# A change to a kernel

A Trainium2 kernel in raw Bass. Each change is traced through the code before it is run; then its result is given, and at the end why.

## The inputs

From the reference program:

~~~python
kernel_name = 'mk_gps_d2_gnn_r16_e8c618'
~~~

The reference program's inputs, by name, type and shape:

~~~text
x: float32 [3125, 256]
src: int32 [100000]
dst: int32 [100000]
edge_type_64: int32 [100000]
edge_weight: float32 [100000]
edge_weight_n2: float32 [100000]
L0_gnn_query_emb: float32 [256]
L0_gnn_Wq: float32 [256, 256]
L0_gnn_bq: float32 [256]
L0_gnn_Wk: float32 [256, 256]
L0_gnn_bk: float32 [256]
L0_gnn_Wv: float32 [256, 256]
L0_gnn_bv: float32 [256]
L0_gnn_rel_w: float32 [64, 64]
L0_gnn_Wo: float32 [256, 256]
L0_gnn_bo: float32 [256]
L0_gnn_gamma: float32 [256]
L0_gnn_beta: float32 [256]
L0_mix_Wq: float32 [4, 256, 256]
L0_mix_Wk: float32 [4, 256, 256]
L0_mix_Wv: float32 [4, 256, 256]
L0_mix_Wo: float32 [4, 256, 256]
L0_mix_bo: float32 [4, 256]
L0_mix_ln1_g: float32 [4, 256]
L0_mix_ln1_b: float32 [4, 256]
L0_mix_W1: float32 [4, 256, 1024]
L0_mix_b1: float32 [4, 1024]
L0_mix_W2: float32 [4, 1024, 256]
L0_mix_b2: float32 [4, 256]
L0_mix_ln2_g: float32 [4, 256]
L0_mix_ln2_b: float32 [4, 256]
L0_ffn_gate_w: float32 [256, 16]
L0_ffn_gate_b: float32 [16]
L0_ffn_w1: float32 [16, 256, 512]
L0_ffn_w2: float32 [16, 256, 512]
L0_ffn_w3: float32 [16, 512, 256]
L1_gnn_gamma: float32 [256]
L1_gnn_beta: float32 [256]
L1_gnn_W_in: float32 [256, 256]
L1_gnn_b_in: float32 [256]
L1_gnn_W_out: float32 [256, 256]
L1_gnn_b_out: float32 [256]
L1_gnn_W_x2i: float32 [512, 512]
L1_gnn_b_x2i: float32 [512]
L1_gnn_W_h2h: float32 [256, 512]
L1_mix_Wqkv: float32 [1536, 256]
L1_mix_Wout: float32 [256, 512]
L1_mix_bout: float32 [256]
L1_ffn_attention_mask: float32 [8, 1, 1, 256]
L1_ffn_wr: float32 [256, 1]
L1_ffn_br: float32 [1]
L1_ffn_w1: float32 [256, 1024]
L1_ffn_b1: float32 [1024]
L1_ffn_w2: float32 [1024, 256]
L1_ffn_b2: float32 [256]
~~~

## The kernel

This version passes the check below. Parts that the changes do not touch are left out, as marked.

~~~python
import struct
import concourse.bass as bass
from concourse import mybir
from contextlib import ExitStack
F32 = mybir.dt.float32
BF16 = mybir.dt.bfloat16
I32 = mybir.dt.int32
ALU = mybir.AluOpType
ACT = mybir.ActivationFunctionType
AX = mybir.AxisListType
ds = bass.ds
N = 3125
D = 256
P = 128
NT = -(-N // P)
TAIL = N - (NT - 1) * P
NU = 4
E = 100000
EP = 125
EC = E // EP
# ... lines 21 to 30 left out
FILL = 16
# ... lines 32 to 38 left out
NP = NT * P
# ... lines 40 to 44 left out
NX, HX, PICK = 16, 512, 2
XT = (PICK * N + NX * (P - 1)) // P
# ... lines 47 to 62 left out
class LinAtt:
# ... lines 64 to 68 left out
        sb = lambda name, shape, dt=F32: k.sb(c, "l_" + name, shape, dt)
# ... lines 70 to 75 left out
        self.row, self.rowT = sb("row", [P, D]), sb("rowT", [P, 2, P])
# ... lines 77 to 105 left out
    def on_dve(self, dve, T, q, u):
        LH, heads = self.LH, self.heads
        wide = lambda x: x.unsqueeze(2).to_broadcast([P, LH, self.LD])
# ... lines 109 to 165 left out
    def finish_dve(self, dve):
        chunks = lambda x: x.rearrange("p (c n) -> p c n", c=2)
        dve.wait_ge(self.s_bd, 1)
        dve.tensor_tensor(self.CD[:, :, :], self.DOT[:, :].rearrange("p (c n) -> p c n", c=self.LC),
                          self.bd[:, :].unsqueeze(1).to_broadcast([P, self.LC, P]), ALU.mult).then_inc(self.s_cd, 1)
# ... lines 171 to 176 left out
        dve.tensor_scalar(self.M2[:, :, :], chunks(self.pt[:, :]), 1.0 / N, None, ALU.mult)
# ... lines 178 to 193 left out
class Kernel:
    def __init__(self, nc, a):
        self.nc, self.a = nc, a
        self.ctx = ExitStack()
        self.sems, self.live = None, []
    def sb(self, ctx, name, shape, dt=F32):
        return ctx.enter_context(self.nc.sbuf_tensor(name, shape, dt))
    def pb(self, ctx, name, shape, dt=F32):
        return ctx.enter_context(self.nc.psum_tensor(name, shape, dt))
    def sem(self, name):
        s = self.sems.enter_context(self.nc.semaphore(name))
        self.live.append(s)
        return s
    def soft_sems(self, name, n):
        return [self.ctx.enter_context(self.nc.semaphore(f"{name}{i}")) for i in range(n)]
    def stage(self, build, *args):
        with ExitStack() as self.sems:
            self.live = []
            build(*args)
            with self.nc.Block() as block:
                @block.gpsimd
                def _(pool):
                    for s in self.live:
                        pool.sem_clear(s)
    def dram(self, name, shape, dt=F32):
        return self.nc.dram_tensor(name, shape, dt, kind="Internal").ap()
    def constants(self):
        nc, c = self.nc, self.ctx
        self.identf = identf = self.sb(c, "identf", [P, P])
        self.identb = identb = self.sb(c, "identb", [P, P], BF16)
        self.ones = ones = self.sb(c, "ones", [P, P])
        self.lower = lower = self.sb(c, "lower", [P, P])
        self.iota_t = iota_t = self.sb(c, "iota_t", [P, P])
        self.eps = eps = self.sb(c, "eps", [P, 1])
        self.zeros = self.sb(c, "zeros", [P, P])
        scratch = ExitStack()
        iota_i = self.sb(scratch, "iota_i", [P, P], I32)
        c_set, c_io = self.sem("c_set"), self.sem("c_io")
        with scratch, nc.Block() as block:
            @block.gpsimd
            def _(pool):
                pool.iota(iota_i[:, :], pattern=[[1, P]], base=0, channel_multiplier=0).then_inc(c_io, 1)
                pool.memset(identf[:, :], 0.0)
                pool.memset(ones[:, :], 1.0)
                pool.memset(eps[:, :], EPS)
                pool.drain()
                pool.affine_select(out=identf[:, :], in_=identf[:, :], compare_op=ALU.not_equal, fill=1.0,
                                   base=0, pattern=[[-1, P]], channel_multiplier=1).then_inc(c_set, 1)
                pool.affine_select(out=lower[:, :], in_=ones[:, :], compare_op=ALU.is_gt, fill=0.0,
                                   base=0, pattern=[[1, P]], channel_multiplier=-1)
            @block.vector
            def _(dve):
                dve.wait_ge(c_io, 1)
                dve.tensor_copy(iota_t[:, :], iota_i[:, :])
                dve.wait_ge(c_set, 1)
                dve.tensor_copy(identb[:, :], identf[:, :])
                dve.memset(self.zeros[:, :], 0.0)
    def finish_stats(self, dve, st, mean, var, n):
        dve.tensor_tensor(mean, st[:, 0:n, 1], st[:, 0:n, 4], ALU.subtract)
        dve.tensor_tensor(var, st[:, 0:n, 2], st[:, 0:n, 5], ALU.add)
        dve.drain()
        dve.tensor_tensor(mean, mean, mean, ALU.mult)
        dve.tensor_scalar(var, var, 1.0 / D, None, ALU.mult)
        dve.drain()
        dve.scalar_tensor_tensor(out=var, in0=mean, scalar=0.25, in1=var, op0=ALU.mult, op1=ALU.add)
        dve.drain()
        dve.tensor_tensor(mean, st[:, 0:n, 1], st[:, 0:n, 4], ALU.add)
        dve.drain()
        return dve.tensor_scalar(mean, mean, 0.5, None, ALU.mult)
    def split3(self, dve, parts, x, rest):
        dve.tensor_copy(parts[0], x)
        dve.drain()
        dve.tensor_tensor(rest, x, parts[0], ALU.subtract)
        dve.drain()
        dve.tensor_copy(parts[1], rest)
        dve.drain()
        dve.tensor_tensor(parts[2], rest, parts[1], ALU.subtract)
    def open_up(self):
        nc, a, XN, RES = self.nc, self.a, self.XN, self.RES
        n = self.sem
        x_in, x_st, x_sd, x_xn, x_set, z_tail = (n(f"x_{x}") for x in ("in", "st", "sd", "xn", "set", "z"))
        s_in, s_pin, s_io, s_cp, s_ior = (n(f"q_{x}") for x in ("in", "pin", "io", "cp", "ior"))
# ... lines 276 to 283 stand in the diff
            X, st = sb("x", [P, NT, D]), sb("stats", [P, NT, 6])
            mean, var, rstd, sq = sb("mean", [P, NT]), sb("var", [P, NT]), sb("rstd", [P, NT]), sb("sq", [P, NT])
            WT, WR = sb("wt", [EP, 2, EC]), sb("wr", [EP, 2, EC])
            CF, CROW = self.CELL, sb("crow", [P, 2, 4 * P])
            DI, SI, TI = sb("di", [P, SW], I32), sb("si", [P, SW], I32), sb("ti", [P, SW], I32)
# ... lines 289 to 297 stand in the diff
            pp = self.pb(c, "q_pp", [P, SW])
            ph, pm = self.pb(c, "q_ph", [P, 512]), self.pb(c, "q_pm", [P, 512])
            parts = [self.REC[:, :, 0:6].rearrange("p e (w j) -> p w e j", j=3)[:, :, :, j] for j in range(3)]
            with nc.Block() as block:
                @block.sync
                def _(sp):
                    sp.wait_ge(z_tail, 1)
                    sp.dma_start(X[:, 0:NT - 1, :], a["x"][0:(NT - 1) * P, :].rearrange("(t p) d -> p t d", p=P)).then_inc(x_in, 16)
                    sp.dma_start(X[0:TAIL, NT - 1, :], a["x"][(NT - 1) * P:N, :]).then_inc(x_in, 16)
                    sp.wait_ge(x_set, 1)
                    self.fill(sp, 0, EARLY)
                    sp.wait_ge(s_cd, 16 * -(-EC // P))
                    sp.wait_ge(s_park, 16)
                @block.gpsimd
                def _(pool):
                    pool.iota(SGI[:, :], pattern=[[0, LOW]], base=0, channel_multiplier=1).then_inc(s_io, 1)
                    pool.iota(FARI[:, :], pattern=[[1, EC]], base=CELLS, channel_multiplier=EC).then_inc(s_io, 1)
                    pool.iota(NKI[:, :], pattern=[[P, NT]], base=0, channel_multiplier=1).then_inc(s_io, 1)
                    pool.iota(PI[:, :], pattern=[[0, 1]], base=0, channel_multiplier=1).then_inc(s_io, 1)
                    pool.iota(CPI[:, :], pattern=[[1, 2]], base=249, channel_multiplier=-2).then_inc(s_io, 1)
                    v = self.bd[:, :].rearrange("p (h d) -> p h d", d=32)
                    pool.affine_select(out=v, in_=self.ones[:, :].rearrange("p (h d) -> p h d", d=32), compare_op=ALU.is_ge, fill=0.0,
                                       base=0, pattern=[[-32, P // 32], [0, 32]], channel_multiplier=1)
                    pool.drain()
# ... lines 322 to 330 stand in the diff
                    dve.memset(self.ZERO[:, :], 0.0).then_inc(x_set, 1)
                    dve.memset(self.blk[:, :], 0)
                    dve.memset(K[:, 0, :], FAR)
                    dve.memset(self.rst[:, :, :], 0.0)
                    dve.wait_ge(s_io, 5)
                    dve.tensor_scalar(CPI[:, :], CPI[:, :], 23, None, ALU.logical_shift_left)
                    for j in range(LOW):
                        dve.tensor_scalar(SGI[:, j:j + 1], SGI[:, j:j + 1], j, 1, ALU.arith_shift_right, ALU.bitwise_and)
                    dve.tensor_copy(self.FARF[:, :], FARI[:, :])
                    dve.drain()
                    dve.tensor_scalar(self.C2[:, :], CPI[:, 0:1].bitcast(F32), 1.5, None, ALU.mult).then_inc(s_cp, 1)
                    dve.tensor_scalar(SG[:, :], SGI[:, :], -2.0, 1.0, ALU.mult, ALU.add)
                    dve.tensor_copy(self.pcol[:, :], PI[:, :])
                    dve.tensor_scalar(NKI[:, :], NKI[:, :], 18, BARE, ALU.logical_shift_left, ALU.bitwise_or)
                    dve.drain()
                    dve.tensor_tensor(SP[:, 1:], SG[:, 0:LOW - 1], SG[:, 1:], ALU.mult)
                    dve.wait_ge(s_in, 48)
                    live = lambda x: x[0:EP, 0:EC]
                    dve.scalar_tensor_tensor(out=CF[:, :], in0=live(SI), scalar=float(NP), in1=live(DI), op0=ALU.mult, op1=ALU.add).then_inc(s_cf, 1)
                    dve.tensor_scalar(live(YI), live(DI), HL - 1, None, ALU.bitwise_and)
                    dve.drain()
                    dve.tensor_copy(dp[:, :], live(YI))
                    dve.drain()
                    dve.tensor_scalar(live(YI), live(DI), 6, None, ALU.arith_shift_right)
                    dve.drain()
                    dve.tensor_copy(dt[:, :], live(YI))
                    dve.drain()
# ... lines 358 to 373 stand in the diff
                            dve.tensor_tensor(sq[:, :], rstd[:, :], rstd[:, :], ALU.mult)
                            dve.drain()
                            dve.scalar_tensor_tensor(out=self.rst[:, :, 2], in0=var[:, :], scalar=float(D), in1=sq[:, :], op0=ALU.mult, op1=ALU.mult)
# ... lines 377 to 386 stand in the diff
                    dve.tensor_scalar(live(DI), live(DI), 18, 1 << 30, ALU.logical_shift_left, ALU.bitwise_or)
# ... lines 388 to 394 stand in the diff
                    dve.tensor_tensor(K[0:EP, 0, 0:EC].bitcast(I32), live(DI), live(TI), ALU.bitwise_or)
                    dve.wait_ge(s_hd, 1)
                    dve.tensor_copy(AI[:, :], pm[:, 0:NT])
                    dve.tensor_scalar(EF[:, :], pm[:, 0:NT], 0.5, float(ROW), ALU.is_lt, ALU.mult)
                    dve.drain()
                    dve.tensor_scalar(AI[:, :], AI[:, :], ROW - 1, None, ALU.bitwise_and)
                    dve.tensor_scalar(EF[:, NT - 1:], EF[:, NT - 1:], self.lower[:, TAIL:TAIL + 1], None, ALU.mult)
                    dve.drain()
                    dve.tensor_scalar(AF[:, :], AI[:, :], -1.0, float(ROW), ALU.mult, ALU.add)
                    dve.drain()
                    dve.tensor_copy(AI[:, :], AF[:, :])
                    dve.drain()
                    dve.tensor_scalar(AI[:, :], AI[:, :], ROW - 1, None, ALU.bitwise_and)
                    dve.drain()
                    dve.tensor_tensor(AF[:, :], AI[:, :], EF[:, :], ALU.add)
                    dve.drain()
                    dve.tensor_tensor(MN[:, :, :], self.iota_t[:, 0:ROW].unsqueeze(1).to_broadcast([P, NT, ROW]), AF[:, :].unsqueeze(2).to_broadcast([P, NT, ROW]), ALU.is_lt)
                    more = K[:, 0, EC:EC + NT * ROW].rearrange("p (t j) -> p t j", j=ROW)
                    dve.drain()
                    dve.copy_predicated(more, MN[:, :, :], NKI[:, :].bitcast(F32).unsqueeze(2).to_broadcast([P, NT, ROW]))
                    dve.drain()
                @block.scalar
                def _(act):
                    for dst, x in ((DI, "dst"), (SI, "src"), (TI, "edge_type_64")):
                        act.dma_start(dst[0:EP, 0:EC], a[x].rearrange("(p e) -> p e", p=EP)).then_inc(s_in, 16)
                    for w, x in enumerate(("edge_weight", "edge_weight_n2")):
                        act.dma_start(WT[:, w, :], a[x].rearrange("(p e) -> p e", p=EP)).then_inc(s_pin, 16)
                    act.activation(ior[:, :, :], self.iota_t[0:EP, 0:HL].unsqueeze(2).to_broadcast([EP, HL, HC]), ACT.Copy).then_inc(s_ior, 1)
                    act.wait_ge(s_cp, 1)
                    act.activation(self.REC[:, :, 6:7], CPI[:, 0:1].bitcast(F32).unsqueeze(1).to_broadcast([EP, EC, 1]), ACT.Copy)
                    self.load_front(act, 0)
                    self.load_back(act, 0)
                    act.wait_ge(s_pin, 32)
                    act.activation(parts[0], WT[:, :, :], ACT.Copy).then_inc(s_p0, 1)
                    for h in range(2):
                        act.wait_ge(s_ct, h + 1)
                        whole = min(4, EC // P - 4 * h)
                        cells = lambda x: x.rearrange("p (q n) -> p q n", n=P)[:, 0:whole, 0:EP]
                        last = act.activation(cells(CROW[:, h, :]), cells(pp[:, h * 512:h * 512 + 512]), ACT.Copy)
                        if whole < 4:
                            rest = slice(whole * P, whole * P + EP)
                            last = act.activation(CROW[0:EC % P, h, rest], pp[0:EC % P, h * 512:h * 512 + 512][:, rest], ACT.Copy)
                        last.then_inc(s_cr, 1)
                        act.wait_ge(s_cr, h + 1)
                        for q in range(4 * h, min(4 * h + 4, -(-EC // P))):
                            rows = min(P, EC - q * P)
                            act.dma_start(self.cell_tab[q * P:q * P + rows, :], CROW[0:rows, h, (q % 4) * P:(q % 4) * P + EP]).then_inc(s_cd, 16)
                    act.wait_ge(x_st, 1)
                    act.activation(rstd[:, :], var[:, :], ACT.Sqrt, bias=self.eps[:, :]).then_inc(x_sd, 1)
                    act.wait_ge(x_xn, NT)
                    act.dma_start(self.xn_tab.rearrange("(t p) d -> p t d", p=P), XN[:, :, :]).then_inc(s_park, 16)
                    act.activation(RES[:, :, :], XN[:, :, :], ACT.Copy)
                    act.wait_ge(s_w1, 1)
                    act.activation(parts[1], WR[:, :, :], ACT.Copy).then_inc(s_p1, 1)
                @block.tensor
                def _(pe):
                    pe.wait_ge(s_cf, 1)
                    for q in range(-(-EC // P)):
                        rows = min(P, EC - q * P)
                        last = pe.transpose(pp[0:rows, q * P:q * P + EP], CF[:, q * P:q * P + rows], self.identf[0:EP, 0:EP])
                        if q == 3:
                            last.then_inc(s_ct, 1)
                    last.then_inc(s_ct, 1)
# ... lines 458 to 469 stand in the diff
        return [1 << j for j in reversed(range(max(k - TOP, 0)))]
    def compare(self, dve, g, m):
        old, new = self.KEYS[:, g % 2, :], self.KEYS[:, 1 - g % 2, :]
        low = lambda x: x.rearrange("p (n t m) -> p n t m", t=2, m=m)[:, :, 0, :]
        high = lambda x: x.rearrange("p (n t m) -> p n t m", t=2, m=m)[:, :, 1, :]
        dve.tensor_tensor(low(new), low(old), high(old), ALU.min)
        dve.tensor_tensor(high(new), low(old), high(old), ALU.max).then_inc(self.s_cx, 1)
        dve.drain()
    def flip(self, dve, g, k):
        key = self.KEYS[:, g % 2, :]
        if k == 1:
            x = key.rearrange("p (n t m) -> p n t m", t=2, m=2)[:, :, 1, :]
            dve.tensor_scalar(x, x, -1.0, None, ALU.mult)
        elif k < TOP:
            x = key.rearrange("p (n q m) -> p n q m", q=4, m=1 << (k - 1))[:, :, 1:3, :]
            dve.tensor_scalar(x, x, -1.0, None, ALU.mult)
        elif k == TOP:
            dve.tensor_scalar(key[:, 0:SW // 2], key[:, 0:SW // 2], self.SG[:, 0:1], None, ALU.mult)
            dve.tensor_scalar(key[:, SW // 2:], key[:, SW // 2:], self.SG[:, 0:1], -1.0, ALU.mult, ALU.mult)
        elif k <= TOP + LOW:
            by = self.SP[:, k - TOP:k - TOP + 1] if k < TOP + LOW else self.SG[:, LOW - 1:LOW]
            dve.tensor_scalar(key, key, by, None, ALU.mult).then_inc(self.s_flip, 1)
        dve.drain()
    def sort_on_dve(self, dve):
        g, halves = 0, 0
        self.flip(dve, 0, 1)
        for k in range(1, TOP + LOW + 1):
            if k > TOP:
                yield
                yield
                halves += 2
                dve.wait_ge(self.s_ka, halves)
                for m in self.across(k):
                    self.compare(dve, g, m)
                    g += 1
                    yield
                yield
                yield
                halves += 2
                dve.wait_ge(self.s_ka, halves)
            for m in self.within(k):
                self.compare(dve, g, m)
                g += 1
                if m == 1:
                    self.flip(dve, g, k + 1)
                yield
    def turn_half(self, pe, g, halves):
        need(pe, self.s_ka, halves)
        for b in range(4):
            cols = slice((halves % 2 * 4 + b) * P, (halves % 2 * 4 + b + 1) * P)
            last = pe.transpose(self.turned[:, b * P:(b + 1) * P], self.KEYS[:, g % 2, cols], self.identf[:, :])
        last.then_inc(self.s_tk, 1)
    def sort_on_pe(self, pe):
        g, halves = 0, 0
        for k in range(1, TOP + LOW + 1):
            if k > TOP:
                pe.wait_ge(self.s_flip, k - TOP)
                for _ in range(2):
                    self.turn_half(pe, g, halves)
                    halves += 1
                    yield
                for m in self.across(k):
                    g += 1
                    yield
                pe.wait_ge(self.s_cx, g)
                for _ in range(2):
                    self.turn_half(pe, g, halves)
                    halves += 1
                    yield
            for m in self.within(k):
                g += 1
                yield
    def back_half(self, act, g, halves):
        act.wait_ge(self.s_tk, halves + 1)
        act.activation(self.KEYS[:, g % 2, halves % 2 * (SW // 2):(halves % 2 + 1) * (SW // 2)], self.turned, ACT.Copy).then_inc(self.s_ka, 1)
    def sort_on_act(self, act):
        g, halves = 0, 0
        for k in range(1, TOP + LOW + 1):
            if k > TOP:
                for _ in range(2):
                    self.back_half(act, g, halves)
                    halves += 1
# ... lines 552 to 555 left out
                for _ in range(2):
                    self.back_half(act, g, halves)
                    halves += 1
# ... lines 559 to 562 left out
    def order_rows(self):
# ... lines 564 to 568 left out
        with ExitStack() as c:
# ... lines 570 to 578 left out
            with nc.Block() as block:
# ... lines 580 to 594 left out
                def _(dve):
# ... lines 596 to 614 left out
                    halves = lambda x: x.rearrange("p (f c) -> p f c", f=2)
                    dve.tensor_tensor(halves(LW[:, :]), halves(first), BI[:, :].unsqueeze(2).to_broadcast([P, 2, P]), ALU.subtract)
                    dve.drain()
                    dve.tensor_copy(LB[:, :], LW[:, :])
                    dve.tensor_copy(TF[:, :], halves(LW[:, :])[:, :, 0])
# ... lines 620 to 623 left out
                    dve.tensor_scalar(VB[:, :], SIDX[:, :, :].rearrange("r p b -> r (p b)"), N - 0.5, -BIG, ALU.is_gt, ALU.mult)
# ... lines 625 to 649 left out
    def place_pairs(self, pool, count):
        for _ in range(count):
            if self.placed < EC:
# ... lines 653 to 667 left out
    def fill(self, eng, first, end):
        rows = NP // FILL
        for b in range(first, end):
            table, done = self.pairs[b // FILL], self.s_zero[b // FILL]
            part = table[b % FILL * rows * NP:(b % FILL + 1) * rows * NP, :].rearrange("(p d) c -> p (d c)", p=P).rearrange("p (k z) -> p k z", z=NZ)
            eng.dma_start(part, self.ZERO[:, :].unsqueeze(1).to_broadcast([P, 2 * rows * NP // P // NZ, NZ])).then_inc(done, 16)
# ... lines 674 to 756 left out
    def att_rows(self, keep):
# ... lines 758 to 760 left out
        s_set, s_rel, s_oh, s_q, s_k, s_sc, s_d, s_ex, s_va, s_vw, s_a, s_ev = (n(f"a_{x}") for x in (
# ... lines 762 to 767 left out
        with ExitStack() as c:
# ... lines 769 to 784 left out
            with nc.Block() as block:
                @block.sync
                def _(sp):
                    for half in range(2):
                        sp.dma_start(relf[half * NREL:(half + 1) * NREL, :], a["L0_gnn_rel_w"]).then_inc(s_rel, 16)
                    def step(i, u):
                        on, t, r = tile(i, u, 0, UB, RB)
                        if on and r % HB2 == 0:
                            h = t // HB2 % AHEAD
                            need(sp, s_oh, t // HB2 - AHEAD + 1)
# ... lines 795 to 804 left out
                def _(pool):
                    for t in range(RB):
# ... lines 807 to 811 left out
                        for j in range(ROW):
                            pool.indirect_dma_start(KV[t % UB][:, j, :], None, self.kv_tab, bass.IndirectOffsetOnAxis(self.SIDX[:, t * ROW + j:t * ROW + j + 1], 0),
                                                    bounds_check=N - 1, oob_is_err=False).then_inc(s_got[t % UB], 16)
                @block.vector
                def _(dve):
# ... lines 817 to 825 left out
                    for half in range(2):
                        part = slice(half * NREL, (half + 1) * NREL)
# ... lines 828 to 830 left out
                    def onehots(q):
# ... lines 832 to 834 left out
                        for w, here in enumerate((self.pcol, pc2)):
                            dve.tensor_scalar(ohT[:, h, w, :, :], dlb[:, g, :, :], here[:, :], None, ALU.is_equal)
                        dve.tensor_scalar(otT[:, h, :, :], tyb[:, g, :, :], pc64[:, :], None, ALU.is_equal).then_inc(s_oh, 1)
# ... lines 838 to 840 left out
                    for q in range(RB // 2 + 1):
# ... lines 842 to 844 left out
                        for t in both if on else ():
                            dve.wait_ge(s_q, t + 1)
                            dve.wait_ge(s_got[t % UB], 16 * ROW * (t // UB + 1))
                            dve.tensor_tensor(byhead(t1[:, t % 2, :, :]), byhead(KV[t % UB][:, :, 0:D]), rel[t % NQ].unsqueeze(2).to_broadcast(deep), ALU.add)
                        for t in range(2 * q - 2, 2 * q) if q else ():
                            v = t % NV
                            dve.wait_ge(s_ex, q)
                            dve.tensor_tensor(VW[:, v, 0:HV, :, 0:HD], KV[t % UB][:, 0:HV, D:].rearrange("p j (h d) -> p j h d", h=HEADS),
                                              VW[:, v, 0:HV, :, HD:].to_broadcast([P, HV, HEADS, HD]), ALU.mult).then_inc(s_vw, 1)
                        if on:
                            dve.drain()
                            for t in both:
                                dve.tensor_tensor(t1[:, t % 2, :, :], t1[:, t % 2, :, :], pq[t % NQ][:, 0:D].unsqueeze(1).to_broadcast([P, ROW, D]), ALU.mult).then_inc(s_k, 1)
# ... lines 858 to 863 left out
                            dve.tensor_tensor(x, x, self.VB[:, ds(2 * q * ROW, 2 * ROW)].rearrange("p (x j) -> p x j", x=2).unsqueeze(3).to_broadcast([P, 2, ROW, HEADS]), ALU.add)
# ... lines 865 to 867 left out
                            dve.tensor_tensor(x, x, top.unsqueeze(2).to_broadcast([P, 2, ROW, HEADS]), ALU.subtract).then_inc(s_d, 1)
# ... lines 869 to 887 left out
                def _(pe):
# ... lines 889 to 891 left out
                    def step(i, u):
# ... lines 893 to 895 left out
                        if on:
                            b, h, g = t % NQ, t // HB2 % NH, t % HB2
                            if g == 0:
                                pe.wait_ge(s_oh, t // HB2 + 1)
# ... lines 900 to 922 left out
    def tail_bias(self, dve, g):
        these = self.RES[:, g * self.GT:(g + 1) * self.GT, :]
        dve.tensor_tensor(these, these, self.fbrow.unsqueeze(1).to_broadcast([P, self.GT, D]), ALU.add)
# ... lines 926 to 996 left out
    def att_nodes(self):
# ... lines 998 to 1002 left out
        s_oh, s_sc, s_pv, s_acc = (n(f"n_{x}") for x in ("oh", "sc", "pv", "acc"))
# ... lines 1004 to 1007 left out
        with ExitStack() as c:
# ... lines 1009 to 1035 left out
            dirs = (slice(None), slice(None, None, -1))
            with nc.Block() as block:
# ... lines 1038 to 1059 left out
                def _(dve):
# ... lines 1061 to 1092 left out
                    dve.tensor_copy(ends[:, 2:4, 1:], ends[:, 2:4, 0:1].to_broadcast([P, 2, HEADS - 1]))
# ... lines 1094 to 1125 left out
                    def step(i, u):
# ... lines 1127 to 1129 left out
                        if on:
                            need(dve, s_pv, t - (UB - 1))
                            dve.tensor_scalar(oh[:, r % UB, :], self.iota_t[:, 0:P], self.DLC[:, at(t)], None, ALU.is_equal).then_inc(s_oh, 1)
# ... lines 1133 to 1173 left out
                def _(pe):
# ... lines 1175 to 1207 left out
                    def step(i, u):
                        on, t, r = tile(i, u, 1, 2 * UB, RB)
                        if on:
                            pe.wait_ge(s_oh, t + 1)
# ... lines 1212 to 1219 left out
    def att_out(self):
# ... lines 1221 to 1228 left out
        with ExitStack() as c:
# ... lines 1230 to 1234 left out
            row, alt, rowT = sb("rows", [P, 2, D]), sb("alt", [P, 2, D]), sb("rowT", [P, 2, 2, P])
# ... lines 1236 to 1239 left out
            with nc.Block() as block:
                @block.sync
                def _(sp):
# ... lines 1243 to 1245 left out
                    for g in range(NT // 5):
                        part = slice(g * 5, g * 5 + 5)
# ... lines 1248 to 1250 left out
                    sp.dma_start(X[0:TAIL, NT - 1, :], a["x"][(NT - 1) * P:N, :]).then_inc(s_x, 16)
# ... lines 1252 to 1261 left out
                def _(dve):
                    dve.memset(X[:, NT - 1, :], 0.0).then_inc(s_x, 1)
                    dve.tensor_scalar(none[:, :, :], total, 0.0, None, ALU.is_equal)
# ... lines 1265 to 1268 left out
                    def step(i, u):
                        on, t, r = tile(i, u, 0, NU, NT)
                        if on:
# ... lines 1272 to 1275 left out
                            dve.tensor_tensor(heads(alt[:, b, :]), heads(VS[:, at(t), :].squeeze(1)), none[:, at(t), :].squeeze(1).unsqueeze(2).to_broadcast([P, HEADS, HD]), ALU.mult)
# ... lines 1277 to 1342 left out
    def load_front(self, eng, layer):
# ... lines 1344 to 1346 left out
        for j, x in enumerate(("ln1_g", "ln1_b")):
            eng.dma_start(self.cols[:, 2 * j:2 * j + 2], w(x).rearrange("(c p) -> p c", p=P)).then_inc(self.s_front, 16)
        eng.dma_start(self.brow[:, 0, :], w("bo").partition_broadcast(P)).then_inc(self.s_front, 16)
    def load_back(self, eng, layer):
        w = lambda x: self.a["L0_mix_" + x][at(layer), :].squeeze(0)
        for first, size, x in ((4, 2, "ln2_g"), (6, 2, "ln2_b"), (8, 8, "b1")):
            eng.dma_start(self.cols[:, first:first + size], w(x).rearrange("(c p) -> p c", p=P)).then_inc(self.s_back, 16)
        eng.dma_start(self.brow[:, 1, :], w("b2").partition_broadcast(P)).then_inc(self.s_back, 16)
        eng.dma_start(self.Wo[:, :, :], self.a["L0_mix_Wo"][at(layer), :, :].squeeze(0).rearrange("(c p) f -> p c f", p=P)).then_inc(self.s_back, 16)
    def mix0(self):
# ... lines 1357 to 1364 left out
        S = {x: n("m_" + x) for x in names}
        S0 = dict(zip(("pc0", "pc1", "pwf"), self.soft_sems("m_first", 3)))
        s = lambda x: S0[x] if x in S0 else S[x]
        with ExitStack() as c:
# ... lines 1369 to 1371 left out
            g1, b1, g2, b2, bf = (self.cols[:, x:x + k] for x, k in ((0, 2), (2, 2), (4, 2), (6, 2), (8, FC)))
            mean, rstd = sb("mean", [P, NT]), sb("rstd", [P, NT])
            row, rowT = sb("rows", [P, 2, D]), sb("rowT", [P, 2, 2, P])
# ... lines 1375 to 1387 left out
            crow, same, place = sb("crow", [EP, 2, MT, EP]), sb("same", [EP, 2, 2, MT, EP], BF16), sb("place", [EP, 2, MT])
# ... lines 1389 to 1392 left out
            met = [banks[b][0:EP, 0:8 * MT].rearrange("p (e j) -> p e j", j=8) for b in (6, 7)]
# ... lines 1394 to 1398 left out
            for layer in range(LAYERS):
# ... lines 1400 to 1410 left out
                def load_cells(eng, m):
                    need(eng, s("dE"), m - 1)
                    eng.dma_start(crow[:, m % 2, :, :], self.cell_tab[edges(m), :].partition_broadcast(EP)).then_inc(cell(m), 16)
                def compare_cells(dve, m):
                    dve.wait_ge(cell(m), 16 * (m // 2) + 16)
                    need(dve, s("dP"), m - 1)
                    dve.tensor_tensor(same[:, m % 2, 0, :, :], crow[:, m % 2, :, :], self.CELL[:, edges(m)].unsqueeze(2).to_broadcast([EP, MT, EP]), ALU.is_equal)
                    twins = lambda x: x.rearrange("p (q w) n -> p q w n", w=2)
                    for w in range(2):
                        other = self.CELL[:, edges(m)].rearrange("p (q w) -> p q w", w=2)[:, :, 1 - w]
                        last = dve.tensor_tensor(twins(same[:, m % 2, 1, :, :])[:, :, w, :], twins(crow[:, m % 2, :, :])[:, :, w, :], other.unsqueeze(2).to_broadcast([EP, MT // 2, EP]), ALU.is_equal)
# ... lines 1422 to 1444 left out
                with nc.Block() as block:
# ... lines 1446 to 1481 left out
                    def _(dve):
# ... lines 1483 to 1489 left out
                        def step(i, u):
# ... lines 1491 to 1498 left out
                            if on:
                                dve.wait_ge(s("mm"), t + 1)
                                dve.tensor_copy(VX[:, at(t), :, 0:P], pv[r % 2].rearrange("p (c n) -> p c n", c=2)).then_inc(s("v"), 1)
                                rows = slice(0, TAIL if isinstance(t, int) and t == NT - 1 else P)
                                need(dve, s("cm"), t)
                                dve.wait_ge(s("qk"), t + 1)
                                dve.tensor_tensor(CM[rows, :], CM[rows, :], QK[rows, at(t), D:], ALU.max).then_inc(s("cm"), 1)
                                dve.tensor_tensor(H[:, at(t), :], H[:, at(t), :], brow[:, 0, :].unsqueeze(1), ALU.add)
# ... lines 1507 to 1536 left out
                        def step(i, u):
# ... lines 1538 to 1550 left out
                            if on0:
                                dve.tensor_tensor(mh(QD[:, b0, :]), mh(QK[:, at(t0), 0:D].squeeze(1)), qm[:, b0, :].unsqueeze(2).to_broadcast([P, MH, MD]), ALU.subtract).then_inc(s("qd"), 1)
                            dve.drain()
                            if on:
                                dve.tensor_tensor(mh(QE[:, b, :]), mh(QE[:, b, :]), qs[:, b, :].unsqueeze(2).to_broadcast([P, MH, MD]), ALU.mult).then_inc(s("qr"), 1)
# ... lines 1556 to 1569 left out
                        def rows(g):
# ... lines 1571 to 1576 left out
                            dve.tensor_tensor(these, these, brow[:, 1, :].unsqueeze(1).to_broadcast([P, GT, D]), ALU.add)
                            dve.drain()
                        rows(0)
                        for g in range(NG + 1):
# ... lines 1581 to 1592 left out
                            if g + 1 < NG:
                                rows(g + 1)
# ... lines 1595 to 1659 left out
                    def _(pe):
# ... lines 1661 to 1690 left out
                        def step(i, u):
                            on, t, r = tile(i, u, 0, NU, NT)
                            if on:
                                pe.wait_ge(s("ek"), t + 1)
                                first, final = isinstance(t, int) and t == 0, isinstance(t, int) and t == NT - 1
                                rows = slice(0, TAIL if final else P)
                                for ch in range(2):
                                    last = pe.matmul(pcx[ch], EK[rows, r % 2, ch * P:(ch + 1) * P], VX[rows, at(t), ch, :], start=first, stop=final)
# ... lines 1699 to 1774 left out
    def route(self, ctx, xs_tab):
# ... lines 1776 to 1780 left out
        s_in, s_st, s_sd, s_xn, s_tr, s_tt, s_mm, s_lg, s_d, s_e, s_oh, s_pf, s_z, s_slot, s_turn = (n(f"r_{x}") for x in (
            "in", "st", "sd", "xn", "tr", "tt", "mm", "lg", "d", "e", "oh", "pf", "z", "slot", "turn"))
        s_sc = self.soft_sems("r_sc", NU)
        with ExitStack() as c:
# ... lines 1785 to 1799 left out
            wide = lambda x: x.unsqueeze(2).to_broadcast([P, NT, NX])
            iota_e = self.iota_t[:, 0:NX].unsqueeze(1).to_broadcast([P, NT, NX])
            with nc.Block() as block:
# ... lines 1803 to 1810 left out
                def _(dve):
# ... lines 1812 to 1822 left out
                    for m, oh in ((m1, OH1), (m2, OH2)):
# ... lines 1824 to 1831 left out
                        dve.tensor_tensor(oh[:, :, :], iota_e, wide(ix[:, :]), ALU.is_equal)
# ... lines 1833 to 1838 left out
                    dve.tensor_tensor(OH[:, :, :], OH1[:, :, :], OH2[:, :, :], ALU.add).then_inc(s_oh, 1)
# ... lines 1840 to 1872 left out
                    dve.tensor_tensor(TMP[:, :, :], TMP[:, :, :], tb[:, :].unsqueeze(1).to_broadcast([P, NT, NX]), ALU.add)
# ... lines 1874 to 1895 left out
                def _(pe):
# ... lines 1897 to 1914 left out
                    pe.wait_ge(s_oh, 1)
# ... lines 1916 to 1918 left out
                def _(pool):
# ... lines 1920 to 1922 left out
                    def step(i, u):
                        on, t, r = tile(i, u, 0, NU, NT)
                        if on:
                            rows = TAIL if isinstance(t, int) and t == NT - 1 else P
                            need(pool, s_sc[r], i * 32)
                            for j in range(2):
                                pool.sem_inc(s_turn, 1)
                                pool.indirect_dma_start(xs_tab, bass.IndirectOffsetOnAxis(SLOT[0:rows, t, j:j + 1], 0), XN[0:rows, t, :], None).then_inc(s_sc[r], 16)
# ... lines 1931 to 1934 left out
    def experts(self, xs_tab, ys_tab):
        nc, a, XTILE = self.nc, self.a, self.XTILE
        n = self.sem
        HC = HX // P
# ... lines 1939 to 1942 left out
        with ExitStack() as c:
# ... lines 1944 to 1946 left out
            W1, W2, W3 = sb("W1", [P, XU, 2, HX]), sb("W2", [P, XU, 2, HX]), sb("W3", [P, XU, HC, D])
            sl, hid, hidT, ys = sb("sl", [P, 2, HX]), sb("hid", [P, 2, HX]), sb("hidT", [P, 2, HC, P]), sb("ys", [P, 2, D])
            pt = pb("pt", [P, 2, P])
            ph1, ph2 = [pb(f"ph1{b}", [P, HX]) for b in range(2)], [pb(f"ph2{b}", [P, HX]) for b in range(2)]
            pht = pb("pht", [P, HC, P])
            py = [pb(f"py{b}", [P, D]) for b in range(2)]
            with nc.Block() as block:
# ... lines 1954 to 2017 left out
                def _(pe):
                    def step(i, u):
# ... lines 2020 to 2026 left out
                        if on:
# ... lines 2028 to 2031 left out
                            for W, ph in ((W1, ph1), (W2, ph2)):
                                for ch in range(2):
                                    last = pe.matmul(ph[b][:, :], xT[:, b, ch, :], W[:, r, ch, :], start=ch == 0, stop=ch == 1)
                            last.then_inc(s_h, 1)
                        on, t, r = tile(i, u, 2, XU, XT)
                        if on:
                            pe.wait_ge(s_hid, t + 1)
                            need(pe, s_ht, t)
                            for f in range(HC):
# ... lines 2041 to 2043 left out
                        if on:
# ... lines 2045 to 2048 left out
                            for f in range(HC):
                                last = pe.matmul(py[b][:, :], hidT[:, b, f, :], W3[:, r, f, :], start=f == 0, stop=f == HC - 1)
# ... lines 2051 to 2084 left out
    def batch_norm(self, HB, FIO):
# ... lines 2086 to 2091 left out
        with ExitStack() as c:
# ... lines 2093 to 2101 left out
            with nc.Block() as block:
# ... lines 2103 to 2115 left out
                def _(pool):
                    self.place_pairs(pool, EC - self.placed)
# ... lines 2118 to 2121 left out
                def _(dve):
                    self.norm_rows(dve, rmean[:, :], rstd[:, :], s_st, s_rt, s_xn)
                    dve.wait_ge(s_sum, 1)
                    dve.tensor_scalar(mean[:, :], psum[:, :], 1.0 / N, None, ALU.mult)
# ... lines 2126 to 2144 left out
                def _(act):
# ... lines 2146 to 2151 left out
                    act.activation(var[:, :], pvar[:, :], ACT.Sqrt, scale=1.0 / N, bias=self.eps[:, :]).then_inc(s_sd, 1)
# ... lines 2153 to 2160 left out
                def _(pe):
                    for t in range(NT):
                        rows = slice(0, TAIL if t == NT - 1 else P)
                        pe.wait_ge(s_xn, t + 1)
                        last = pe.matmul(psum[:, :], self.ones[rows, :], XN[rows, t, :], start=t == 0, stop=t == NT - 1)
                    last.then_inc(s_sum, 1)
                    def step(i, u):
                        on, t, r = tile(i, u, 0, NU, NT)
                        if on:
                            first, final = isinstance(t, int) and t == 0, isinstance(t, int) and t == NT - 1
                            rows = slice(0, TAIL if final else P)
                            pe.wait_ge(s_sqr, t + 1)
                            last = pe.matmul(pvar[:, :], self.ones[rows, :], sq[rows, r % 2, :], start=first, stop=final)
# ... lines 2174 to 2196 left out
    def load_strip(self, sp, t, place):
        PC = 2 * NP // 4
# ... lines 2199 to 2203 left out
    def add_tables(self, pool, t, j, place):
        PC = 2 * NP // 4
        strip = place[:, :, :].rearrange("p t d -> p (t d)")
        pool.wait_ge(self.s_whole[0 if place is self.RES else 1], j * 16 + 16)
        for q in range(4):
            cols = slice(q * PC, (q + 1) * PC)
            pool.wait_ge(self.s_part[q % 2], t * 32 + (q // 2 * 16 + 16))
            pool.tensor_tensor(strip[:, cols], strip[:, cols], self.PART[:, q % 2, :], ALU.add).then_inc(self.s_sum, 1)
# ... lines 2212 to 2317 left out
    def gates(self, HB, FIO, AIN):
# ... lines 2319 to 2322 left out
        with ExitStack() as c:
# ... lines 2324 to 2330 left out
            pm = [pb(f"pm{b}", [P, D]) for b in range(2)]
            with nc.Block() as block:
# ... lines 2333 to 2347 left out
                def _(dve):
                    for t in range(NT + 1):
# ... lines 2350 to 2353 left out
                        if t:
# ... lines 2355 to 2357 left out
                            dve.tensor_tensor(RES[:, e, :], RES[:, e, :], pm[b][:, :], ALU.add)
# ... lines 2359 to 2383 left out
                def _(pe):
                    ones, ident = self.ones[0:1, :], self.identf[:, :]
                    for t in range(NT + 1):
# ... lines 2387 to 2398 left out
                        if t:
# ... lines 2400 to 2406 left out
                            pe.matmul(pm[b][:, :], ones, bo[:, :], start=True, stop=False)
                            for ch in range(2):
                                last = pe.matmul(pm[b][:, :], rowT[:, b, 2 + ch, :], self.M2[:, ch, :], start=False, stop=ch == 1)
# ... lines 2410 to 2415 left out
    def last_ffn(self, w_tab, out):
# ... lines 2417 to 2419 left out
        KEEP = max(1, N // 2) - 1
# ... lines 2421 to 2424 left out
        with ExitStack() as c:
# ... lines 2426 to 2440 left out
            with nc.Block() as block:
                @block.sync
                def _(sp):
# ... lines 2444 to 2457 left out
                    sp.dma_start(out[(NT - 1) * P:N, :], RES[0:TAIL, NT - 1, :]).then_inc(s_out, 16)
                    sp.wait_ge(s_out, 16 * (NG + 1))
                @block.vector
                def _(dve):
# ... lines 2462 to 2494 left out
                    dve.tensor_scalar(cand[:, :], G[:, :], gs[:, :], None, ALU.is_equal).then_inc(s_cd, 1)
# ... lines 2496 to 2578 left out
    def run(self, out):
# ... lines 2580 to 2582 left out
        self.pairs, self.cell_tab = [self.dram(f"pairs{h}", [CELLS + E, 2]) for h in range(2)], self.dram("cell_tab", [EC, EP])
# ... lines 2584 to 2589 left out
        RECS = self.sb(table, "REC", [P, EC, 8], BF16)
        self.REC, self.FARC = RECS[0:EP, :, :], self.sb(table, "FARC", [EP, EC])
# ... lines 2592 to 2595 left out
        with ExitStack() as rows:
            self.KEYS = self.sb(rows, "KEYS", [P, 2, SW])
            self.SIDX, self.VB = (self.KEYS[:, j, 0:RB * ROW] for j in range(2))
            self.SIDX = self.SIDX.bitcast(I32)
            self.DLC, self.NDR = self.sb(rows, "DLC", [P, RB]), self.sb(rows, "NDR", [P, SW // ROW])
            self.MASK = self.sb(rows, "MASK", [P, 2, RB])
            self.blk, self.pcol = self.sb(rows, "blk", [1, RB + 2 * UB], I32), self.sb(rows, "pcol", [P, 1])
            with ExitStack() as cells:
                self.CELL, self.FARF, self.C2 = self.sb(cells, "CELL", [EP, EC]), self.sb(cells, "FARF", [EP, EC]), self.sb(cells, "C2", [EP, 1])
                self.ZERO = self.sb(cells, "ZERO", [P, NZ])
                self.Wqkv, self.Wo = self.sb(cells, "Wqkv", [P, 2, 3 * D]), self.sb(cells, "Wo", [P, 2, D])
                self.cols, self.brow = self.sb(cells, "cols", [P, 16]), self.sb(cells, "brow", [P, 2, D])
# ... lines 2608 to 2642 left out
def kernel(**inputs):
# ... lines 2644 to 2651 left out
    out = nc.dram_tensor("out_0_dram", (N, D), F32, kind="ExternalOutput").ap()
# ... lines 2653 to 2655 left out
~~~

## The check

Each version is built for the chip and then run in the instruction-level simulator with its race detector on. The run must end, and the outputs must be finite and agree with the reference within bounds. A version can fail by a data race, a semaphore race, a deadlock, NaN or inf, wrong values, a read of memory that it has not written, or a refusal by the build. The simulator fills memory that was never written with NaN and refuses most reads of bytes that still belong to an earlier tile.

## Change 1, to the kernel above

~~~diff
--- before.py
+++ after.py
@@ -276,8 +276,8 @@
         s_oh, s_hs, s_cnt, s_hd = (n(f"q_{x}") for x in ("oh", "hs", "cnt", "hd"))
         s_p0, s_w1, s_p1 = (n(f"q_{x}") for x in ("p0", "w1", "p1"))
         s_cf, s_ct, s_cr, s_cd, s_park, s_rec = (n(f"q_{x}") for x in ("cf", "ct", "cr", "cd", "park", "rec"))
-        HC, HL, HH = 50, 64, N // 64 + 1
-        NB = EC // HC
+        HC, HL, HH = 40, 64, N // 64 + 1
+        NB = EC // (2 * HC)
         K, SG, SP = self.KEYS, self.SG, self.SP
         with ExitStack() as c:
             sb = lambda name, shape, dt=F32: self.sb(c, "q_" + name, shape, dt)
@@ -289,9 +289,9 @@
             SGI = sb("sgi", [P, LOW], I32)
             FARI, CPI = sb("fari", [EP, EC], I32), sb("cpi", [EP, 2], I32)
             YI = sb("yi", [P, SW], I32)
-            ohp, oht, ior = sb("ohp", [EP, 2, HL, HC], BF16), sb("oht", [EP, 2, HH, HC], BF16), sb("ior", [EP, HL, HC], BF16)
+            ohp, oht, ior = sb("ohp", [EP, 2, 2, HL, HC], BF16), sb("oht", [EP, 2, 2, HH, HC], BF16), sb("ior", [EP, HL, HC], BF16)
             dp, dt = sb("dp", [EP, EC], BF16), sb("dt", [EP, EC], BF16)
-            CNT, UP = sb("cnt", [HL, 2 * NT]), sb("up", [HL, P])
+            CNT, FOLD = sb("cnt", [P, 2 * NT]), sb("fold", [P, 2, P])
             NKI, PI = sb("nki", [P, NT], I32), sb("pi", [P, 1], I32)
             AI, AF, EF = sb("ai", [P, NT], I32), sb("af", [P, NT]), sb("ef", [P, NT])
             MN = sb("mn", [P, NT, ROW], I32)
@@ -322,9 +322,12 @@
                     pool.affine_select(out=v, in_=v, compare_op=ALU.is_ge, fill=0.0,
                                        base=31, pattern=[[32, P // 32], [0, 32]], channel_multiplier=-1)
                     pool.memset(self.REC[:, :, 7:8], 2.0 ** 121)
-                    pool.memset(UP[:, 0:HL], 0.0)
-                    pool.tensor_copy(UP[:, HL:], self.identf[0:HL, 0:HL])
-                    pool.memset(CNT[:, HH:], 0.0).then_inc(s_rec, 1)
+                    pool.memset(CNT[:, HH:], 0.0)
+                    pool.memset(FOLD[:, :, :], 0.0)
+                    pool.drain()
+                    for w in range(2):
+                        last = pool.tensor_tensor(FOLD[:, w, w * HL:w * HL + HL], self.identf[:, 0:HL], self.identf[:, HL:], ALU.add)
+                    last.then_inc(s_rec, 1)
                 @block.vector
                 def _(dve):
                     dve.memset(X[:, NT - 1, :], 0.0).then_inc(z_tail, 1)
@@ -358,16 +361,17 @@
                     dve.wait_ge(s_ior, 1)
                     for b in range(NB):
                         need(dve, s_hs, b - 1)
-                        cols = slice(b * HC, b * HC + HC)
-                        dve.tensor_tensor(ohp[:, b % 2, :, :], dp[:, cols].unsqueeze(1).to_broadcast([EP, HL, HC]), ior[:, :, :], ALU.is_equal)
-                        dve.tensor_tensor(oht[:, b % 2, :, :], dt[:, cols].unsqueeze(1).to_broadcast([EP, HH, HC]), ior[:, 0:HH, :], ALU.is_equal).then_inc(s_oh, 1)
-                        if b == 1:
+                        cols = slice(b * 2 * HC, b * 2 * HC + 2 * HC)
+                        low, high = (x[:, cols].rearrange("p (j e) -> p j e", j=2) for x in (dp, dt))
+                        dve.tensor_tensor(ohp[:, b % 2, :, :, :], low.unsqueeze(2).to_broadcast([EP, 2, HL, HC]), ior[:, :, :].unsqueeze(1).to_broadcast([EP, 2, HL, HC]), ALU.is_equal)
+                        dve.tensor_tensor(oht[:, b % 2, :, :, :], high.unsqueeze(2).to_broadcast([EP, 2, HH, HC]), ior[:, 0:HH, :].unsqueeze(1).to_broadcast([EP, 2, HH, HC]), ALU.is_equal).then_inc(s_oh, 1)
+                        if b == 2:
                             dve.wait_ge(x_in, 32)
                             with dve.Fori(0, NT) as t:
                                 dve.bn_stats(st[:, at(t), :], X[:, at(t), :])
                             dve.drain()
                             self.finish_stats(dve, st, mean[:, :], var[:, :], NT).then_inc(x_st, 1)
-                        elif b == 2:
+                        elif b == 3:
                             dve.wait_ge(x_sd, 1)
                             dve.reciprocal(rstd[:, :], rstd[:, :])
                             dve.drain()
@@ -377,10 +381,10 @@
                             with dve.Fori(0, NT) as t:
                                 dve.tensor_scalar(XN[:, at(t), :], X[:, at(t), :], mean[:, at(t)], rstd[:, at(t)],
                                                   ALU.subtract, ALU.mult).then_inc(x_xn, 1)
-                        elif b == 8:
+                        elif b == 5:
                             dve.wait_ge(s_p0, 1)
                             dve.tensor_tensor(WR[:, :, :], WT[:, :, :], parts[0], ALU.subtract).then_inc(s_w1, 1)
-                        elif b == 10:
+                        elif b == 7:
                             dve.wait_ge(s_p1, 1)
                             dve.tensor_tensor(parts[2], WR[:, :, :], parts[1], ALU.subtract)
                     dve.tensor_tensor(self.FARC[:, :], CF[:, :], self.FARF[:, :], ALU.subtract)
@@ -388,7 +392,10 @@
                     dve.tensor_scalar(live(SI), live(SI), 6, None, ALU.logical_shift_left)
                     dve.wait_ge(s_rec, 1)
                     dve.wait_ge(s_hs, NB)
-                    dve.tensor_copy(CNT[:, 0:HH], ph[0:HL, 0:HH]).then_inc(s_cnt, 1)
+                    for j in range(2):
+                        rows = slice(j * HL, j * HL + HL)
+                        last = dve.tensor_copy(CNT[rows, 0:HH], ph[rows, j * HH:j * HH + HH])
+                    last.then_inc(s_cnt, 1)
                     dve.drain()
                     dve.tensor_tensor(live(DI), live(DI), live(SI), ALU.bitwise_or)
                     dve.drain()
@@ -458,12 +465,14 @@
                     for b in range(NB):
                         pe.wait_ge(s_oh, b + 1)
                         for e in range(HC):
-                            last = pe.matmul(ph[0:HL, 0:HH], ohp[:, b % 2, :, e], oht[:, b % 2, :, e], start=b == 0 and e == 0, stop=b == NB - 1 and e == HC - 1)
+                            last = pe.matmul(ph[:, 0:2 * HH], ohp[:, b % 2, :, :, e].rearrange("p j q -> p (j q)"), oht[:, b % 2, :, :, e].rearrange("p j q -> p (j q)"),
+                                             start=b == 0 and e == 0, stop=b == NB - 1 and e == HC - 1)
                         last.then_inc(s_hs, 1)
                     pe.wait_ge(s_cnt, 1)
                     halves = CNT[:, :].rearrange("p (t w) -> p w t", w=2)
-                    pe.matmul(pm[:, 0:NT], self.identf[0:HL, :], halves[:, 0, :], start=True, stop=False)
-                    pe.matmul(pm[:, 0:NT], UP[:, :], halves[:, 1, :], start=False, stop=True).then_inc(s_hd, 1)
+                    for w in range(2):
+                        last = pe.matmul(pm[:, 0:NT], FOLD[:, w, :], halves[:, w, :], start=w == 0, stop=w == 1)
+                    last.then_inc(s_hd, 1)
     def within(self, k):
         return [1 << j for j in reversed(range(min(k, TOP)))]
     def across(self, k):
~~~

### Trace

1. The hunks, in order.
- Hunk 1: `HC` goes 50 to 40, and `NB = EC // (2 * HC)` gives 800 // 80 = 10 where it was 16.
- Hunk 2: `ohp` and `oht` gain a pair axis; `CNT` grows to 128 partitions; `UP` is replaced by `FOLD` [P, 2, P].
- Hunk 3: Pool clears `CNT[:, HH:]` and `FOLD`, drains, and adds two halves of `identf` into `FOLD`; `s_rec` moves to the last add.
- Hunk 4: DVE builds one-hots for two groups of 40 edges per trip; the side jobs move to b = 2 and 3.
- Hunk 5: the later side jobs move to b = 5 and 7.
- Hunk 6: two copies take the diagonal blocks of `ph` into `CNT`; `s_cnt` is on the second.
- Hunk 7: the PE matmul writes `ph[:, 0:2 * HH]`, and two matmuls with `FOLD` write `pm[:, 0:NT]`.

2. Constants. N = 3125, so HH = 3125 // 64 + 1 = 49; HL = 64; NT = 25; EC = 800. For b = 0 `cols` is 0:80, for b = 5 it is 400:480, for b = 9 it is 720:800. All 800 edges per partition are covered once, with no remainder. `rearrange("p (j e) -> p j e", j=2)` gives e = 40 = HC. The side jobs at 2, 3, 5 and 7 all fall inside range(10), so none is skipped.

3. Are the new DVE operands legal? `low.unsqueeze(2).to_broadcast([EP, 2, HL, HC])` has element steps (40, 0, 1): three free dims. `ior` broadcast has steps (0, 40, 1), and the outputs are contiguous. The passing kernel has the same rank: `dve.tensor_tensor(x, x, top.unsqueeze(2).to_broadcast([P, 2, ROW, HEADS]), ALU.subtract)`. The Trainium skill (DVE scalar operands page) describes this layout as three 3-D patterns, which fits three free dims beside the partition. Shapes agree: [125, 2, 64, 40] for `ohp` and [125, 2, 49, 40] for `oht`. Values 0..63 and 0..48 are exact in bf16.

4. Is `ior` written in the new shape before it is read? ACT writes `to_broadcast([EP, HL, HC])`, which follows HC = 40, and increments `s_ior`; DVE has `dve.wait_ge(s_ior, 1)` ahead of the loop. `ior[:, 0:HH, :]` stays inside 64 rows. Closed.

5. Double buffering. At b DVE does `need(dve, s_hs, b - 1)`, and PE increments `s_hs` once per trip. At b = 2 the wait is for 1, so trip 0's matmuls on slot 0 are complete. At b = 9 it is for 8, so trip 7's reads of slot 1 are complete. PE waits `s_oh >= b + 1`, and that increment rides on the `oht` write, after the `ohp` write on the same queue. Both slots are ordered.

6. The PE operands. `ohp[:, b % 2, :, :, e]` has steps 64*40 = 2560 for j and 40 for q, so `(j q)` merges to 128 columns of step 40. For `oht` the steps are 49*40 = 1960 and 40, merging to 98 columns. Contraction is over 125 partitions on both sides. Output [128, 98] fp32 takes 392 bytes of one 2 KiB bank. A column step of 40 lies within the range the tensor-engine page gives for fast weight load. `start` is true only at b = 0, e = 0, covering all four quadrants, and `stop` only at b = 9, e = 39. `ph` holds one accumulation group. Legal and correctly opened.

7. Do the cross terms contaminate the counts? Row j*64+q and column k*49+h accumulate products of group j's low with group k's high. Only j = k is a true pair. The copies read `ph[rows, j * HH:j * HH + HH]` with rows 0:64 at columns 0:49 and rows 64:128 at columns 49:98. These are the diagonal blocks; columns 0:49 of rows 64:128 are ignored.

8. `CNT` and its writers. DVE writes `CNT[rows, 0:HH]` for both row halves; Pool clears column 49 on all 128 partitions. Every element of [128, 50] is therefore written. Each copy keeps its partitions (0 to 0, 64 to 64) and has one PSUM input. `dve.wait_ge(s_hs, NB)` waits for 10, so no matmul is still writing the bank `ph`.

9. `FOLD` by hand. `identf[:, 0:HL] + identf[:, HL:]` has a one at (p, q) when p = q or p = q + 64. It lands at columns 0:64 for w = 0 and 64:128 for w = 1; the rest is zero from the memset. Thus FOLD[p, w, m] = 1 exactly when m = 64w + p % 64. A node 128t + m has high = 2t + w and low = m - 64w. `halves[:, w, :]` reads `CNT[:, 2t + w]`. For node 200: t = 1, m = 72, high 3 = 2*1 + 1, low 8, and 64 + 8 = 72. The sum over the two partition halves gives the full count.

10. Order in Pool: can the adds overtake the memset of `FOLD`? `pool.drain()` stands between them. Both adds read SBUF on the partitions they write, so no core reads another core's output. Does `s_rec` on the second add cover the first? Each core starts the second instruction after finishing its share of the first (GPSIMD page), and completion needs all eight cores, so yes. The `REC` and `CNT` memsets precede the drain. `identf` was finished in the earlier block of `constants`.

11. Does PE see `FOLD`? PE waits only `s_cnt`. DVE executes `dve.wait_ge(s_rec, 1)` before the copies, and the second copy increments `s_cnt`. The path Pool, `s_rec`, DVE, `s_cnt`, PE orders both `FOLD` and the cleared column. The first DVE copy precedes the second in a strict FIFO engine, whose next instruction follows the pipeline flush. `pe.wait_ge(s_cnt, 1)` closes it. In `pm` the w = 0 matmul starts and w = 1 stops, incrementing `s_hd` once, as `dve.wait_ge(s_hd, 1)` expects.

12. Does moving the side jobs make a cycle? ACT's order is `s_p0`, the two `s_ct` halves, `x_st`, `x_sd`, `x_xn` to 25, `s_w1`, `s_p1`. DVE gives `s_cf` before the loop, so PE's transposes run; `x_st` at b = 2, waits `x_sd` and gives `x_xn` at 3, waits `s_p0` and gives `s_w1` at 5, waits `s_p1` at 7. Each wait follows what ACT needs to reach its increment. `x_in` depends on `z_tail`, given at DVE's start. No cycle.

13. Space. `ohp` goes 12800 to 20480 bytes per partition, `oht` 9800 to 15680, `ior` 6400 to 5120, and 512 bytes of `UP` become 1024. Growth is 12792 bytes. `X`, `XN` and `RES` look like 25600 bytes each, so the stage is heavily filled. `NZ` and several allocations are in left-out lines, so the total cannot be formed; this is the open risk.

14. Leftovers. No printed line still names `UP`. The low and high views are unpacked at once from `cols`, so no late binding arises.

15. Weighing. Counting, folding, semaphores and slot reuse all close. The riskiest new access is PE's read of `FOLD`, closed by DVE's `dve.wait_ge(s_rec, 1)` ahead of the copy that increments `s_cnt`. What remains is an allocation refusal from 12.5 KiB of growth, which no printed line establishes. The forecast is a pass.

Verdict before the run: it passes the check (chance of passing: 84 in 100).

### Result

The version passed the check.

## Why change 1 passed

A near version failed with a data race:

~~~text
PsumBankConflict: PSUM bank conflict (core 0): PE WRITE(q_pm) and the earlier PE WRITE(q_pm) both use PSUM bank 3, partitions 0-31, and nothing orders them: the earlier instruction is PE instruction #408 and engine PE is only synchronized with PE instructions through #407. PSUM collision: two Tensor Engine matmuls from different row tiles (stationary operands at SBUF partitions 0 and 64, tiling mode 64x128) write the same PSUM bank quadrant (partitions 0-127 and 0-127) without ordering. The PE array runs different row tiles of one tiling mode concurrently; on trn2 this is NRT error 1004 (PSUM_COLLISION) at 4 or more fp32 columns per matmul and silently wrong sums at 1-2 columns.
[cut]
~~~

From that version to this one:

~~~diff
--- before.py
+++ after.py
@@ -292,5 +292,5 @@
             ohp, oht, ior = sb("ohp", [EP, 2, 2, HL, HC], BF16), sb("oht", [EP, 2, 2, HH, HC], BF16), sb("ior", [EP, HL, HC], BF16)
             dp, dt = sb("dp", [EP, EC], BF16), sb("dt", [EP, EC], BF16)
-            CNT, SWAP = sb("cnt", [P, 2 * NT, 2]), sb("swap", [P, P])
+            CNT, FOLD = sb("cnt", [P, 2 * NT]), sb("fold", [P, 2, P])
             NKI, PI = sb("nki", [P, NT], I32), sb("pi", [P, 1], I32)
             AI, AF, EF = sb("ai", [P, NT], I32), sb("af", [P, NT]), sb("ef", [P, NT])
@@ -323,7 +323,10 @@
                                        base=31, pattern=[[32, P // 32], [0, 32]], channel_multiplier=-1)
                     pool.memset(self.REC[:, :, 7:8], 2.0 ** 121)
+                    pool.memset(CNT[:, HH:], 0.0)
+                    pool.memset(FOLD[:, :, :], 0.0)
+                    pool.drain()
                     for w in range(2):
-                        pool.tensor_copy(SWAP[:, w * HL:w * HL + HL], self.identf[:, HL - w * HL:P - w * HL])
-                    pool.memset(CNT[:, HH:, :], 0.0).then_inc(s_rec, 1)
+                        last = pool.tensor_tensor(FOLD[:, w, w * HL:w * HL + HL], self.identf[:, 0:HL], self.identf[:, HL:], ALU.add)
+                    last.then_inc(s_rec, 1)
                 @block.vector
                 def _(dve):
@@ -390,5 +393,8 @@
                     dve.wait_ge(s_rec, 1)
                     dve.wait_ge(s_hs, NB)
-                    dve.tensor_copy(CNT[:, 0:HH, :], ph[:, 0:2 * HH].rearrange("p (j h) -> p h j", j=2)).then_inc(s_cnt, 1)
+                    for j in range(2):
+                        rows = slice(j * HL, j * HL + HL)
+                        last = dve.tensor_copy(CNT[rows, 0:HH], ph[rows, j * HH:j * HH + HH])
+                    last.then_inc(s_cnt, 1)
                     dve.drain()
                     dve.tensor_tensor(live(DI), live(DI), live(SI), ALU.bitwise_or)
@@ -464,9 +470,7 @@
                         last.then_inc(s_hs, 1)
                     pe.wait_ge(s_cnt, 1)
-                    halves = CNT[:, :, :].rearrange("p (t w) j -> p w j t", w=2)
+                    halves = CNT[:, :].rearrange("p (t w) -> p w t", w=2)
                     for w in range(2):
-                        for j in range(2):
-                            rows = slice(j * HL, j * HL + HL)
-                            last = pe.matmul(pm[:, 0:NT], (self.identf if w == j else SWAP)[rows, :], halves[rows, w, j, :], start=w + j == 0, stop=w + j == 2)
+                        last = pe.matmul(pm[:, 0:NT], FOLD[:, w, :], halves[:, w, :], start=w == 0, stop=w == 1)
                     last.then_inc(s_hd, 1)
     def within(self, k):
~~~

The easiest place to break was the fold of the two partition halves of `CNT` into `pm`. This version does it with `pe.matmul(pm[:, 0:NT], FOLD[:, w, :], halves[:, w, :], start=w == 0, stop=w == 1)`. Both operands span all 128 partitions from partition 0, so both matmuls use the full array and there is one row tile. Queue order is then enough for the shared bank, and the sum of the two halves happens inside the contraction.

The near version summed the halves by accumulation instead. Its `rows = slice(j * HL, j * HL + HL)` took stationary operands at partitions 0 and 64, all writing `pm[:, 0:NT]`. Its message names `q_pm`, bank 3, those two start partitions and "tiling mode 64x128"; the earlier write is PE instruction #408. The pair is likely w = 0, j = 0 against w = 0, j = 1.

The deciding rule is in the message and also in the Trainium skill (the PSUM page): different row tiles may not write one bank at the same time, and software must order them. With NT = 25 columns the message's case is error 1004; neither version was run on a chip here.

The two copies into `CNT[rows, 0:HH]`, which stack the halves on 128 partitions, make the single full-height contraction possible.

The trace in hindsight. The forecast was right, but the trace never asked about row tiles. Step 11 accepted the two `pm` matmuls from their start and stop flags alone; steps 8 and 9 give the facts that matter, `CNT` and `FOLD` filled on all 128 partitions.

Step 11 also leans on "whose next instruction follows the pipeline flush". The Trainium skill (VectorE page) calls that flush a start-to-start gap, not a data-visibility fence. By that page's model the second copy is held, since it starts in quadrant 2 after one starting in quadrant 0, so the first has finished.

The counts recompute: NB = 10, 128 and 98 columns, 12792 bytes of growth. Step 13 could not form the space total because lines are left out; the successful build settles it.

To carry over. When a change splits a contraction over partition halves, check the start partitions of the stationary operands of all matmuls that accumulate into one PSUM bank quadrant: halves starting at 0 and 64 in one tiling mode are different row tiles and need ordering, while one full-height contraction does not.
